# Attention kernel: schedule of score-forming and maxima-transposing jobs on the two-bank PSUM ring

A Trainium2 kernel in raw Bass, reviewed for correctness before it was run.

## The reference

~~~python
import numpy as np
import jax
import jax.numpy as jnp
def _softmax(x, axis=-1):
    return jax.nn.softmax(x, axis=axis)
def _gelu(x):
    return jax.nn.gelu(x, approximate=True)
def _silu(x):
    return jax.nn.silu(x)
def _sigmoid(x):
    return jax.nn.sigmoid(x)
def _layernorm(x, axis=-1, eps=1e-05):
    m = jnp.mean(x, axis=axis, keepdims=True)
    v = jnp.var(x, axis=axis, keepdims=True)
    return (x - m) / jnp.sqrt(v + eps)
def _scatter_add(tgt, idx, src, axis=0):
    return tgt.at[idx].add(src)
def _segment_sum(src, seg, n):
    return jax.ops.segment_sum(src, seg, n)
kernel_name = 'mk_adaln_d2_jaxref_r8_e24b9f'
def setup_inputs(seed: int=0):
    np.random.seed(seed)
    _w = jnp.asarray
    def _L0_attn_setup():
        import math
        import jax, jax.numpy as jnp
        import numpy as np
        N_HEAD = 16
        def _reference_tuple_inner(x, W_dq, W_uq, W_dkv, W_uk, W_uv, W_o):
            B, T, C = x.shape
            nh = N_HEAD
            hs = C // nh
            kvl = W_dkv.shape[0]
            k_eff = (W_dq.T @ W_uq.T @ W_uk).reshape(nh, hs, kvl)
            v_eff = (W_uv.T @ W_o.T).reshape(kvl, nh, hs).transpose(1, 0, 2)
            c_kv = x @ W_dkv.T
            q = (x @ W_dq.T @ W_uq.T).reshape(B, T, nh, hs).transpose(0, 2, 1, 3)
            q_lat = jnp.einsum('bhtd,hdl->bhtl', q, k_eff)
            attn = jnp.einsum('bhtl,bsl->bhts', q_lat, c_kv) / math.sqrt(hs)
            causal_mask = jnp.triu(jnp.ones((T, T), bool), k=1)
            attn = jnp.where(causal_mask[None, None], -jnp.inf, attn)
            attn = jax.nn.softmax(attn, axis=-1)
            ctx = jnp.einsum('bhts,bsl->bhtl', attn, c_kv)
            y = jnp.einsum('bhtl,hld->bhtd', ctx, v_eff).transpose(0, 2, 1, 3).reshape(B, T, C)
            return (y, c_kv)
        key = jax.random.key(seed)
        ks = jax.random.split(key, 7)
        B, T, C = (4, 256, 128)
        QL, KVL = (32, 32)
        s = 0.02
        return {'x': jax.random.normal(ks[0], (B, T, C), jnp.float32), 'W_dq': jax.random.normal(ks[1], (QL, C), jnp.float32) * s, 'W_uq': jax.random.normal(ks[2], (C, QL), jnp.float32) * s, 'W_dkv': jax.random.normal(ks[3], (KVL, C), jnp.float32) * s, 'W_uk': jax.random.normal(ks[4], (C, KVL), jnp.float32) * s, 'W_uv': jax.random.normal(ks[5], (C, KVL), jnp.float32) * s, 'W_o': jax.random.normal(ks[6], (C, C), jnp.float32) * s}
    _L0_attn_in = _L0_attn_setup()
    def _L0_ffn_setup():
        import jax, jax.numpy as jnp
        import numpy as np
        BLOCK_SIZE = 32
        FP6_E2M3_MAX = 7.5
        def _build_fp6_e2m3_grid():
            vals = set()
            for bits in range(64):
                s = bits >> 5 & 1
                e = bits >> 3 & 3
                m = bits & 7
                v = m / 8.0 if e == 0 else (1.0 + m / 8.0) * 2.0 ** (e - 1)
                vals.add(-v if s else v)
            return np.array(sorted(vals), dtype=np.float32)
        _GRID = jnp.asarray(_build_fp6_e2m3_grid())
        def _nearest_on_grid(x, grid):
            idx = jnp.clip(jnp.searchsorted(grid, x), 0, grid.shape[0] - 1)
            idx_lo = jnp.maximum(idx - 1, 0)
            v_hi = grid[idx]
            v_lo = grid[idx_lo]
            return jnp.where(jnp.abs(x - v_lo) <= jnp.abs(x - v_hi), v_lo, v_hi)
        def _mx_quantize(t, eps=1e-30):
            rows, K = t.shape
            blocks = t.reshape(rows, K // BLOCK_SIZE, BLOCK_SIZE)
            scales = jnp.maximum(jnp.max(jnp.abs(blocks), axis=-1) / FP6_E2M3_MAX, eps)
            q = _nearest_on_grid(blocks / scales[..., None], _GRID)
            return (q, scales)
        key = jax.random.key(seed)
        k1, k2, k3 = jax.random.split(key, 3)
        x = jax.random.normal(k1, (8, 1024, 128), dtype=jnp.float32)
        weight = jax.random.normal(k2, (128, 128), dtype=jnp.float32) * 0.02
        bias = jax.random.normal(k3, (128,), dtype=jnp.float32) * 0.02
        return {'x': x, 'weight': weight, 'bias': bias}
    _L0_ffn_in = _L0_ffn_setup()
    _L0_c = _w((lambda *s: np.random.randn(*s).astype(np.float32) * 0.05)(4, 128))
    _L0_wmod = _w((lambda *s: np.random.randn(*s).astype(np.float32) * 0.05)(128, 6 * 128) * 128 ** (-0.5))
    def _L1_attn_setup():
        import jax, jax.numpy as jnp
        import numpy as np
        H = 16
        def _rope(x, cos, sin):
            xr = x.reshape(*x.shape[:-1], -1, 2)
            re, im = (xr[..., 0], xr[..., 1])
            out_re = re * cos - im * sin
            out_im = re * sin + im * cos
            return jnp.stack([out_re, out_im], axis=-1).reshape(x.shape)
        key = jax.random.key(seed)
        ks = jax.random.split(key, 5)
        B, T, D = (2, 256, 128)
        s = 1.0 / np.sqrt(D)
        return {'embedding_word': jax.random.normal(ks[0], (B, T, D), jnp.float32), 'wq': jax.random.normal(ks[1], (D, D), jnp.float32) * s, 'wk': jax.random.normal(ks[2], (D, D), jnp.float32) * s, 'wv': jax.random.normal(ks[3], (D, D), jnp.float32) * s, 'wo': jax.random.normal(ks[4], (D, D), jnp.float32) * s}
    _L1_attn_in = _L1_attn_setup()
    def _L1_ffn_setup():
        import jax, jax.numpy as jnp
        import numpy as np
        TOPK = 8
        BN_EPS = 1e-05
        key = jax.random.key(seed)
        ks = jax.random.split(key, 5)
        b, n, d = (2, 128, 128)
        h, nk, kd = (8, 32, 128)
        ne = nk * nk
        scale = 0.02
        return {'inputs': jax.random.normal(ks[0], (b, n, d), jnp.float32), 'gamma': jnp.ones((d,), jnp.float32), 'beta': jnp.zeros((d,), jnp.float32), 'w_q': jax.random.normal(ks[1], (2 * h * kd, d), jnp.float32) * scale, 'keys': jax.random.normal(ks[2], (h, nk, 2, kd), jnp.float32) * scale, 'key_in': jax.random.normal(ks[3], (ne, d), jnp.float32) * scale, 'key_out': jax.random.normal(ks[4], (ne, d), jnp.float32) * scale}
    _L1_ffn_in = _L1_ffn_setup()
    _L1_c = _w((lambda *s: np.random.randn(*s).astype(np.float32) * 0.05)(4, 128))
    _L1_wmod = _w((lambda *s: np.random.randn(*s).astype(np.float32) * 0.05)(128, 6 * 128) * 128 ** (-0.5))
    _d = {'L0_attn_x': _L0_attn_in['x'], 'L0_attn_W_dq': _L0_attn_in['W_dq'], 'L0_attn_W_uq': _L0_attn_in['W_uq'], 'L0_attn_W_dkv': _L0_attn_in['W_dkv'], 'L0_attn_W_uk': _L0_attn_in['W_uk'], 'L0_attn_W_uv': _L0_attn_in['W_uv'], 'L0_attn_W_o': _L0_attn_in['W_o'], 'L0_ffn_weight': _L0_ffn_in['weight'], 'L0_ffn_bias': _L0_ffn_in['bias'], 'L0_c': _L0_c, 'L0_wmod': _L0_wmod, 'L1_attn_wq': _L1_attn_in['wq'], 'L1_attn_wk': _L1_attn_in['wk'], 'L1_attn_wv': _L1_attn_in['wv'], 'L1_attn_wo': _L1_attn_in['wo'], 'L1_ffn_gamma': _L1_ffn_in['gamma'], 'L1_ffn_beta': _L1_ffn_in['beta'], 'L1_ffn_w_q': _L1_ffn_in['w_q'], 'L1_ffn_keys': _L1_ffn_in['keys'], 'L1_ffn_key_in': _L1_ffn_in['key_in'], 'L1_ffn_key_out': _L1_ffn_in['key_out'], 'L1_c': _L1_c, 'L1_wmod': _L1_wmod}
    _x0 = _d['L0_attn_x']
    _d['L0_attn_x'] = jax.random.normal(jax.random.fold_in(jax.random.key(seed), 1), (4, 1024, 128), dtype=_x0.dtype)
    del _x0
    return _d
def reference(L0_attn_x, L0_attn_W_dq, L0_attn_W_uq, L0_attn_W_dkv, L0_attn_W_uk, L0_attn_W_uv, L0_attn_W_o, L0_ffn_weight, L0_ffn_bias, L0_c, L0_wmod, L1_attn_wq, L1_attn_wk, L1_attn_wv, L1_attn_wo, L1_ffn_gamma, L1_ffn_beta, L1_ffn_w_q, L1_ffn_keys, L1_ffn_key_in, L1_ffn_key_out, L1_c, L1_wmod):
    def _L0_attn_ref(x, W_dq, W_uq, W_dkv, W_uk, W_uv, W_o):
        import math
        import jax, jax.numpy as jnp
        import numpy as np
        N_HEAD = 16
        def _reference_tuple_inner(x, W_dq, W_uq, W_dkv, W_uk, W_uv, W_o):
            B, T, C = x.shape
            nh = N_HEAD
            hs = C // nh
            kvl = W_dkv.shape[0]
            k_eff = (W_dq.T @ W_uq.T @ W_uk).reshape(nh, hs, kvl)
            v_eff = (W_uv.T @ W_o.T).reshape(kvl, nh, hs).transpose(1, 0, 2)
            c_kv = x @ W_dkv.T
            q = (x @ W_dq.T @ W_uq.T).reshape(B, T, nh, hs).transpose(0, 2, 1, 3)
            q_lat = jnp.einsum('bhtd,hdl->bhtl', q, k_eff)
            attn = jnp.einsum('bhtl,bsl->bhts', q_lat, c_kv) / math.sqrt(hs)
            causal_mask = jnp.triu(jnp.ones((T, T), bool), k=1)
            attn = jnp.where(causal_mask[None, None], -jnp.inf, attn)
            attn = jax.nn.softmax(attn, axis=-1)
            ctx = jnp.einsum('bhts,bsl->bhtl', attn, c_kv)
            y = jnp.einsum('bhtl,hld->bhtd', ctx, v_eff).transpose(0, 2, 1, 3).reshape(B, T, C)
            return (y, c_kv)
        return _reference_tuple_inner(x, W_dq, W_uq, W_dkv, W_uk, W_uv, W_o)[0]
    def _L0_ffn_ref(x, weight, bias):
        import jax, jax.numpy as jnp
        import numpy as np
        BLOCK_SIZE = 32
        FP6_E2M3_MAX = 7.5
        def _build_fp6_e2m3_grid():
            vals = set()
            for bits in range(64):
                s = bits >> 5 & 1
                e = bits >> 3 & 3
                m = bits & 7
                v = m / 8.0 if e == 0 else (1.0 + m / 8.0) * 2.0 ** (e - 1)
                vals.add(-v if s else v)
            return np.array(sorted(vals), dtype=np.float32)
        _GRID = jnp.asarray(_build_fp6_e2m3_grid())
        def _nearest_on_grid(x, grid):
            idx = jnp.clip(jnp.searchsorted(grid, x), 0, grid.shape[0] - 1)
            idx_lo = jnp.maximum(idx - 1, 0)
            v_hi = grid[idx]
            v_lo = grid[idx_lo]
            return jnp.where(jnp.abs(x - v_lo) <= jnp.abs(x - v_hi), v_lo, v_hi)
        def _mx_quantize(t, eps=1e-30):
            rows, K = t.shape
            blocks = t.reshape(rows, K // BLOCK_SIZE, BLOCK_SIZE)
            scales = jnp.maximum(jnp.max(jnp.abs(blocks), axis=-1) / FP6_E2M3_MAX, eps)
            q = _nearest_on_grid(blocks / scales[..., None], _GRID)
            return (q, scales)
        batch_shape = x.shape[:-1]
        in_features = x.shape[-1]
        x2 = x.astype(jnp.float32).reshape(-1, in_features)
        w2 = weight.astype(jnp.float32)
        xq, xs = _mx_quantize(x2)
        wq, ws = _mx_quantize(w2)
        xd = (xq * xs[..., None]).reshape(x2.shape)
        wd = (wq * ws[..., None]).reshape(w2.shape)
        out = xd @ wd.T + bias
        return out.reshape(*batch_shape, -1)
    def _L1_attn_ref(embedding_word, wq, wk, wv, wo):
        import jax, jax.numpy as jnp
        import numpy as np
        H = 16
        def _rope(x, cos, sin):
            xr = x.reshape(*x.shape[:-1], -1, 2)
            re, im = (xr[..., 0], xr[..., 1])
            out_re = re * cos - im * sin
            out_im = re * sin + im * cos
            return jnp.stack([out_re, out_im], axis=-1).reshape(x.shape)
        x = embedding_word
        B, T, D = x.shape
        dh = D // H
        q = (x @ wq.T).reshape(B, T, H, dh).transpose(0, 2, 1, 3)
        k = (x @ wk.T).reshape(B, T, H, dh).transpose(0, 2, 1, 3)
        v = (x @ wv.T).reshape(B, T, H, dh).transpose(0, 2, 1, 3)
        freqs = 1.0 / 10000.0 ** (jnp.arange(0, dh, 2, dtype=jnp.float32) / dh)
        ang = jnp.arange(T, dtype=jnp.float32)[:, None] * freqs[None, :]
        cos, sin = (jnp.cos(ang), jnp.sin(ang))
        q = _rope(q, cos, sin)
        k = _rope(k, cos, sin)
        scores = jnp.einsum('bhqd,bhkd->bhqk', q, k)
        causal = jnp.triu(jnp.ones((T, T), dtype=bool), k=1)
        scores = jnp.where(causal, -jnp.inf, scores)
        weights = jax.nn.softmax(scores / jnp.sqrt(jnp.float32(dh)), axis=-1)
        out = jnp.einsum('bhqk,bhkd->bhqd', weights, v)
        out = out.transpose(0, 2, 1, 3).reshape(B, T, D)
        return out @ wo.T
    def _L1_ffn_ref(inputs, gamma, beta, w_q, keys, key_in, key_out):
        import jax, jax.numpy as jnp
        import numpy as np
        TOPK = 8
        BN_EPS = 1e-05
        b, n, d = inputs.shape
        h, nk, _, kd = keys.shape
        k = TOPK
        x = inputs.reshape(b * n, d)
        mu = jnp.mean(x, axis=0)
        var = jnp.mean(jnp.square(x - mu), axis=0)
        xn = (x - mu) * jax.lax.rsqrt(var + BN_EPS) * gamma + beta
        q = (xn @ w_q.T).reshape(b, n, 2, h, kd).transpose(2, 0, 1, 3, 4)
        sim = jnp.einsum('pbnhd,hkpd->pbnhk', q, keys)
        s, i = jax.lax.top_k(sim, k)
        sx, sy = (s[0], s[1])
        ix, iy = (i[0], i[1])
        all_scores = (sx[..., :, None] + sy[..., None, :]).reshape(b, n, h, k * k)
        all_idx = (ix[..., :, None] * nk + iy[..., None, :]).reshape(b, n, h, k * k)
        scores, pk = jax.lax.top_k(all_scores, k)
        idx = jnp.take_along_axis(all_idx, pk, axis=-1)
        w_down = key_in[idx]
        w_up = key_out[idx]
        o = jnp.einsum('bnd,bnhkd->bnhk', inputs, w_down)
        o = jax.nn.gelu(o, approximate=False) * jax.nn.softmax(scores, axis=-1)
        return jnp.einsum('bnhk,bnhkd->bnd', o, w_up)
    x = L0_attn_x
    mod = (_silu(L0_c) @ L0_wmod).reshape(L0_c.shape[0], 6, 1, -1)
    sa, ca, ga, sb, cb, gb = (mod[:, 0], mod[:, 1], mod[:, 2], mod[:, 3], mod[:, 4], mod[:, 5])
    ga = (2 * (ga >= 0) - 1) * jnp.maximum(jnp.abs(ga), 0.25)
    gb = (2 * (gb >= 0) - 1) * jnp.maximum(jnp.abs(gb), 0.25)
    h = _layernorm(x, axis=-1) * (1 + ca) + sa
    x = x + ga * _L0_attn_ref(h, L0_attn_W_dq, L0_attn_W_uq, L0_attn_W_dkv, L0_attn_W_uk, L0_attn_W_uv, L0_attn_W_o)
    h = _layernorm(x, axis=-1) * (1 + cb) + sb
    x = x + gb * _L0_ffn_ref(h, L0_ffn_weight, L0_ffn_bias)
    mod = (_silu(L1_c) @ L1_wmod).reshape(L1_c.shape[0], 6, 1, -1)
    sa, ca, ga, sb, cb, gb = (mod[:, 0], mod[:, 1], mod[:, 2], mod[:, 3], mod[:, 4], mod[:, 5])
    ga = (2 * (ga >= 0) - 1) * jnp.maximum(jnp.abs(ga), 0.25)
    gb = (2 * (gb >= 0) - 1) * jnp.maximum(jnp.abs(gb), 0.25)
    h = _layernorm(x, axis=-1) * (1 + ca) + sa
    x = x + ga * _L1_attn_ref(h, L1_attn_wq, L1_attn_wk, L1_attn_wv, L1_attn_wo)
    h = _layernorm(x, axis=-1) * (1 + cb) + sb
    x = x + gb * _L1_ffn_ref(h, L1_ffn_gamma, L1_ffn_beta, L1_ffn_w_q, L1_ffn_keys, L1_ffn_key_in, L1_ffn_key_out)
    return x
_drawn_inputs = setup_inputs
def setup_inputs(seed=0):
    import zlib
    import numpy as np
    out = dict(_drawn_inputs(seed))
    spreads = {'L1_ffn_gamma': (1.0, 0.6), 'L1_ffn_beta': (0.0, 0.8)}
    factors = {'L0_attn_W_dq': 8.0,
     'L0_attn_W_uq': 8.0,
     'L0_attn_W_dkv': 8.0,
     'L0_attn_W_uk': 8.0,
     'L0_attn_W_uv': 8.0,
     'L0_attn_W_o': 8.0,
     'L0_ffn_bias': 8.0,
     'L1_ffn_w_q': 8.0,
     'L1_ffn_keys': 8.0,
     'L1_ffn_key_in': 8.0,
     'L1_ffn_key_out': 8.0}
    for name, (base, spread) in spreads.items():
        noise = np.random.default_rng([zlib.crc32(name.encode()), seed]).standard_normal(out[name].shape)
        drawn = base * np.exp(spread * noise) if base else spread * noise
        out[name] = jnp.asarray(drawn.astype(out[name].dtype))
    for name, factor in factors.items():
        out[name] = (out[name] * factor).astype(out[name].dtype)
    return out
~~~

## The kernel before

This version passed the check below.

Parts that the change does not touch are left out, as marked.

~~~python
from contextlib import ExitStack
import numpy as np
import concourse.bass as bass
from concourse import mybir
F32 = mybir.dt.float32
BF16 = mybir.dt.bfloat16
F16 = mybir.dt.float16
U32 = mybir.dt.uint32
ALU = mybir.AluOpType
ACT = mybir.ActivationFunctionType
AX = mybir.AxisListType
P = 128
B, T, C = 4, 1024, 128
TOK = B * T
NT = TOK // P
TB = T // P
CH = 512
NCH = TOK // CH
NH, DH = 16, 8
QH = 4
NG = NH // QH
L = 32
PARTS = 3
KROWS = PARTS * PARTS * DH
KALL = KROWS + PARTS
TWO_ONES = float(np.uint32(0x3F803F80).view(np.float32))
NEG = -1.0e30
EPS = 1e-5
HS, NK, TOPK = 8, 32, 8
NE = NK * NK
EB = NE // P
# ... lines 32 to 38 left out
def setup(nc, ctx, d, k):
    def sb(name, shape, dt=F32):
        return ctx.enter_context(nc.sbuf_tensor(name, shape, dt))
    k.psum = ctx.enter_context(nc.psum_tensor("psum", [P, 8 * CH], F32))
# ... lines 43 to 60 left out
    k.qs = nc.dram_tensor("q_parts", (PARTS, C, TOK), BF16, kind="Internal").ap()
    k.ks = nc.dram_tensor("k_parts", (PARTS, C, TOK), BF16, kind="Internal").ap()
def setup_attention(nc, ctx, k):
    def sb(name, shape, dt=F32):
        return ctx.enter_context(nc.sbuf_tensor(name, shape, dt))
# ... lines 66 to 77 left out
def weights(nc, d, k):
    with ExitStack() as ctx:
        def sb(name, shape, dt=F32):
            return ctx.enter_context(nc.sbuf_tensor(name, shape, dt))
        def sem(name):
            return ctx.enter_context(nc.semaphore(name))
# ... lines 84 to 273 left out
                    link(nc.vector.tensor_scalar(mt[:, :, j, :], gabs[:, :, :], 0.25, None, ALU.max))
                    link(nc.vector.scalar_tensor_tensor(out=mt[:, :, j, :], in0=sg, scalar=-1.0,
                                                        in1=mt[:, :, j, :], op0=ALU.add, op1=ALU.mult))
                nc.vector.tensor_scalar(k.mod_t[:, :, :, 2, :], k.mod_t[:, :, :, 2, :], 1.0, None, ALU.add)
                nc.vector.tensor_copy(k.gate[:, :, :].rearrange("p (b u) c -> p b u c", b=B),
                                      bcast(k.mod_t[:, 1, :, 3, :], 2, NCH // B))
def norm_stats(nc, dve, k, link, var_ready, rstd_ready):
    with dve.Fori(0, NT) as n:
        last = nc.vector.bn_stats(k.stats[:, bass.ds(n, 1), :].rearrange("p a s -> p (a s)"),
                                  k.X[:, bass.ds(n, 1), :].rearrange("p a c -> p (a c)"))
        last.then_inc(link.sem, 1)
    link.count += NT
    dve.wait_ge(link.sem, link.count)
    mean = [k.stats[:, :, 1], k.stats[:, :, 4]]
    m2 = [k.stats[:, :, 2], k.stats[:, :, 5]]
    nc.vector.tensor_tensor(k.tmp[:, 0, :], mean[0], mean[1], ALU.add)
    nc.vector.tensor_tensor(k.tmp[:, 1, :], mean[0], mean[1], ALU.subtract)
    link(nc.vector.tensor_tensor(k.tmp[:, 2, :], m2[0], m2[1], ALU.add))
    nc.vector.tensor_scalar(k.mean[:, :], k.tmp[:, 0, :], 0.5, None, ALU.mult)
    nc.vector.tensor_tensor(k.tmp[:, 3, :], k.tmp[:, 1, :], k.tmp[:, 1, :], ALU.mult)
    link(nc.vector.tensor_scalar(k.tmp[:, 2, :], k.tmp[:, 2, :], 1.0 / C, EPS, ALU.mult, ALU.add))
    nc.vector.scalar_tensor_tensor(out=k.tmp[:, 0, :], in0=k.tmp[:, 3, :], scalar=0.25, in1=k.tmp[:, 2, :],
                                   op0=ALU.mult, op1=ALU.add).then_inc(var_ready, 1)
    dve.wait_ge(rstd_ready, 1)
def norm_root(nc, pool, k, var_ready, rstd_ready):
    pool.wait_ge(var_ready, 1)
    nc.gpsimd.tensor_tensor(k.rstd[:, :], k.tmp[:, 0, :], k.half[:, :], ALU.pow).then_inc(rstd_ready, 1)
def each(engine, n, body):
    body(0, True, False)
    with engine.Fori(1, n - 1) as i:
        body(i, False, False)
    return body(n - 1, False, True)
class Chain:
    def __init__(self, engine, sem):
        self.engine, self.sem, self.count = engine, sem, 0
    def __call__(self, ins):
        self.count += 1
        ins.then_inc(self.sem, 1)
        self.engine.wait_ge(self.sem, self.count)
def normalise(nc, dve, k, out, tile, rows=CH // P):
    for j in range(rows):
        last = nc.vector.tensor_scalar(out[:, j, :], k.X[:, bass.ds(tile + j, 1), :].rearrange("p a c -> p (a c)"),
                                       k.mean[:, bass.ds(tile + j, 1)], k.rstd[:, bass.ds(tile + j, 1)],
                                       ALU.subtract, ALU.mult)
    return last
def project(nc, d, k, layer):
    with ExitStack() as ctx:
        def sb(name, shape, dt=F32):
            return ctx.enter_context(nc.sbuf_tensor(f"{name}_{layer}", shape, dt))
        def sem(name):
            return ctx.enter_context(nc.semaphore(f"{name}_{layer}"))
        rope = layer == 1
        xn = [sb(f"xn{u}", [P, CH // P, C]) for u in range(2)]
        ht = [sb(f"ht{u}", [P, CH]) for u in range(2)]
        parts = [[sb(f"parts{u}{w}", [P, PARTS, CH], BF16) for w in range(2)] for u in range(2)]
        rest = [[sb(f"rest{u}{w}", [P, CH]) for w in range(2)] for u in range(2)]
        if rope:
            trig = sb("trig", [P, 2, T])
            turn = [sb(f"turn{w}", [P, 3, CH]) for w in range(2)]
        chain = sem("p_chain")
        trig_in = sem("p_trig")
        var_ready, rstd_ready = sem("p_var"), sem("p_rstd")
        xn_ready, xt_ready, h_ready = sem("p_xn"), sem("p_xt"), sem("p_h")
        proj_done = sem("p_proj")
        hi_ready = sem("p_hi")
        act_free = sem("p_act_free")
        dve_free = sem("p_dve_free")
        rest_ready = sem("p_rest")
        full_ready = sem("p_full")
        mid_ready = sem("p_mid")
        held = sem("p_held")
        parts_ready = sem("p_parts")
        stored = [[sem(f"p_stored{u}{w}") for w in range(2)] for u in range(2)]
        bank_q, bank_r, bank_v = (k.bank[2], k.bank[4]), (k.bank[3], k.bank[5]), k.bank[6]
        weights_qk = ([k.w_q1[:, 0, :], k.w_k1[:, 0, :]] if rope else [k.w_q0[:, :], k.w_k0[:, :]])
        weight_v = k.w_v1 if rope else k.w_v0
        with nc.Block() as block:
            @block.sync
            def _(sp):
                if rope:
                    sp.dma_start(trig[:, :, :], d["trig"]).then_inc(trig_in, 16)
                with sp.Fori(0, NCH // 2) as it:
                    for u in range(2):
                        for w, scratch in enumerate((k.qs, k.ks)):
                            sp.wait_ge(parts_ready, 4 * it + (2 * u + w + 1))
                            sp.dma_start(scratch[:, :, bass.ds((2 * it + u) * CH, CH)].rearrange("a c t -> c a t"),
                                         parts[u][w][:, :, :]).then_inc(stored[u][w], 16)
                for u in range(2):
                    for w in range(2):
                        sp.wait_ge(stored[u][w], 16 * (NCH // 2))
            @block.vector
            def _(dve):
                norm_stats(nc, dve, k, Chain(dve, chain), var_ready, rstd_ready)
                if rope:
                    dve.wait_ge(trig_in, 16)
                for u in range(2):
                    normalise(nc, dve, k, xn[u], u * (CH // P)).then_inc(xn_ready, 1)
                def pair(it, first, last):
                    for u in range(2):
                        dve.wait_ge(proj_done, 2 * it + (u + 1))
                        if rope:
                            for w in range(2):
                                if not (first and u == 0):
                                    dve.wait_ge(hi_ready, 4 * it + (2 * u + w - 1))
                                nc.vector.tensor_tensor(turn[w][:, 0, :], bank_q[w],
                                                        trig[:, 0, u * CH:(u + 1) * CH], ALU.mult)
                                nc.vector.tensor_tensor(turn[w][:, 1, :], bank_r[w],
                                                        trig[:, 1, u * CH:(u + 1) * CH], ALU.mult).then_inc(dve_free, 1)
                            for w in range(2):
                                dve.wait_ge(dve_free, 4 * it + (2 * u + w + 1))
                                nc.vector.tensor_tensor(turn[w][:, 2, :], turn[w][:, 0, :], turn[w][:, 1, :],
                                                        ALU.add).then_inc(full_ready, 1)
                        for w in range(2):
                            dve.wait_ge(hi_ready, 4 * it + (2 * u + w + 1))
                            if not first:
                                dve.wait_ge(parts_ready, 4 * it + (2 * u + w - 3))
                            source = turn[w][:, 2, :] if rope else bank_q[w]
                            ins = nc.vector.tensor_tensor(rest[u][w][:, :], source, parts[u][w][:, 0, :], ALU.subtract)
                            ins.then_inc(rest_ready, 1)
                        if not last:
                            dve.wait_ge(xt_ready, 2 * it + (u + 1))
                            normalise(nc, dve, k, xn[u], (2 * it + (u + 2)) * (CH // P)).then_inc(xn_ready, 1)
                each(dve, NCH // 2, pair)
            @block.tensor
            def _(pe):
                def pair(it, first, last):
                    for u in range(2):
                        pe.wait_ge(xn_ready, 2 * it + (u + 1))
                        if not first:
                            pe.wait_ge(h_ready, 2 * it + (u - 1))
                        for j in range(CH // P):
                            ins = nc.tensor.transpose(k.bank[u][:, j * P:(j + 1) * P], xn[u][:, j, :], k.ident[:, :])
                        ins.then_inc(xt_ready, 1)
                        pe.wait_ge(h_ready, 2 * it + (u + 1))
                        if not (first and u == 0):
                            pe.wait_ge(act_free, 2 * it + u)
                            pe.wait_ge(dve_free if rope else rest_ready, 4 * it + 2 * u)
                        for w in range(2):
                            nc.tensor.matmul(bank_q[w], weights_qk[w], ht[u][:, :], start=True, stop=True)
                            if rope:
                                nc.tensor.matmul(bank_r[w], (k.w_q1, k.w_k1)[w][:, 1, :], ht[u][:, :],
                                                 start=True, stop=True)
                        for j in range(CH // P):
                            ins = nc.tensor.matmul(bank_v[:, j * C:(j + 1) * C], ht[u][:, j * P:(j + 1) * P],
                                                   weight_v[:, :], start=True, stop=True)
                        ins.then_inc(proj_done, 1)
                each(pe, NCH // 2, pair)
            @block.scalar
            def _(act):
                def pair(it, first, last):
                    for u in range(2):
                        act.wait_ge(xt_ready, 2 * it + (u + 1))
                        if not first:
                            act.wait_ge(proj_done, 2 * it + (u - 1))
                        act.sem_inc(held, 1)
                        nc.scalar.activation(ht[u][:, :], k.bank[u], ACT.Identity,
                                             bias=k.mod_c[:, layer, 0, bass.ds(it, 1)],
                                             scale=k.mod_c[:, layer, 1, bass.ds(it, 1)]).then_inc(h_ready, 1)
                        act.wait_ge(proj_done, 2 * it + (u + 1))
                        for w in range(2):
                            if rope:
                                act.wait_ge(full_ready, 4 * it + (2 * u + w + 1))
                            if not first:
                                act.wait_ge(stored[u][w], 16 * it)
                            nc.scalar.activation(parts[u][w][:, 0, :], turn[w][:, 2, :] if rope else bank_q[w],
                                                 ACT.Copy).then_inc(hi_ready, 1)
                        nc.scalar.activation(k.V[:, bass.ds((2 * it + u) * (CH // P), CH // P), :],
                                             bank_v.rearrange("p (n c) -> p n c", c=C), ACT.Copy).then_inc(act_free, 1)
                        for w in range(2):
                            act.wait_ge(rest_ready, 4 * it + (2 * u + w + 1))
                            nc.scalar.activation(parts[u][w][:, 1, :], rest[u][w][:, :], ACT.Copy).then_inc(mid_ready, 1)
                each(act, NCH // 2, pair)
            @block.gpsimd
            def _(pool):
                norm_root(nc, pool, k, var_ready, rstd_ready)
                def pair(it, first, last):
                    for u in range(2):
                        for w in range(2):
                            pool.wait_ge(mid_ready, 4 * it + (2 * u + w + 1))
                            nc.gpsimd.tensor_tensor(parts[u][w][:, 2, :], rest[u][w][:, :], parts[u][w][:, 1, :],
                                                    ALU.subtract).then_inc(parts_ready, 1)
                each(pool, NCH // 2, pair)
PIECES = [(h, max(1, CH // w) if w <= CH // 2 else 1, t, k0, w)
          for t in range(TB)
          for k0, w in [(0, min(CH, (t + 1) * P))] + ([(CH, (t + 1) * P - CH)] if (t + 1) * P > CH else [])
          for h in range(0, QH, max(1, CH // w) if w <= CH // 2 else 1)]
HALF = TB // 2
STEPS = [([(0, 0)], 0)] + [([(TB - j, 0), (j, j * P)], 0) for j in range(1, HALF)] + [([(HALF, HALF * P)], HALF * P)]
NS = len(STEPS)
SHARES = [[(key, c0, c1) for key, col in parts
           for c0, c1 in ((col, min(col + T - key * P, CH)), (max(col, CH), col + T - key * P)) if c0 < c1]
          for parts, _ in STEPS]
RING = 2
JOBS = 2 + len(PIECES) + 1
FIRST_JOBS = len(PIECES) + 1
PBUF = 2 * QH
EARLY = 15
FORM_SLOTS = 19
AHEAD = 4
LEAD = 2
TURN_SLOT = 15
def pieces_at(slot):
    a, b = (min(len(PIECES), max(0, -(-len(PIECES) * (slot + AHEAD + i) // FORM_SLOTS))) for i in range(2))
    return range(a, b)
def ring_job(n):
    return n + (2 if n >= EARLY else 0)
def attention(nc, k, layer):
    with ExitStack() as ctx:
        def sb(name, shape, dt=F32):
            return ctx.enter_context(nc.sbuf_tensor(f"{name}_{layer}", shape, dt))
        def sem(name):
            return ctx.enter_context(nc.semaphore(f"{name}_{layer}"))
        qop = [sb(f"qop{s}", [P, QH, T], BF16) for s in range(NG)]
        kop = [sb(f"kop{s}", [P, QH, T], BF16) for s in range(NG)]
        vop = [sb(f"vop{s}", [P, TB, QH, 32]) for s in range(2)]
        probs = sb("probs", [P, PBUF, T])
        out_sb = sb("out_sb", [P, T])
        neg_max = sb("neg_max", [P, QH, TB])
        neg_two = sb("neg_two", [P, 2, QH, HALF])
        left = sb("left", [P, QH * TB])
        max_parts = sb("max_parts", [P, PARTS, QH * TB], BF16)
        MAXROWS = PARTS * QH * TB
        max_t = sb("max_t", [MAXROWS, P], BF16)
        recip = sb("recip", [P, 2, TB // 2, QH])
        op_clear = sem("a_op_clear")
        v_clear = sem("a_v_clear")
        loaded = [sem(f"a_loaded{s}") for s in range(NG)]
        v_ready = sem("a_v")
        ring_full = sem("a_ring_full")
        ring_read = sem("a_ring_read")
        small = sem("a_small")
        parts_ready = sem("a_max_parts")
        max_in = sem("a_max_in")
        scored = sem("a_scored")
        exped = sem("a_exped")
        summed = sem("a_summed")
        out_ready = sem("a_out")
        rcp = sem("a_rcp")
        held = sem("a_held")
        score = [k.psum[:, 0:T], k.psum[:, T:2 * T]]
        out_ps = [k.bank[4], k.bank[5]]
        ring = [k.bank[6], k.bank[7]]
        LOADS = 16 * 2 * PARTS * PARTS
        QB = NG
        def job0(it, g):
            return (QB * JOBS) * it + (FIRST_JOBS + JOBS * g), (FIRST_JOBS + JOBS * g) % RING
        with nc.Block() as block:
            @block.sync
            def _(sp):
                def load(batch, g):
                    at = bass.ds(batch * T, T)
                    chans = slice(g * QH * DH, (g + 1) * QH * DH)
                    for i in range(PARTS):
                        for j in range(PARTS):
                            r = PARTS * DH * i + DH * j
                            for op, scratch, part in ((qop, k.qs, i), (kop, k.ks, j)):
                                sp.dma_start(op[g][r:r + DH, :, :],
                                             scratch[part, chans, at].rearrange("(h d) t -> d h t", d=DH)
                                             ).then_inc(loaded[g], 16)
                def store_max(done, g):
                    sp.wait_ge(ring_read, done)
                    sp.dma_start(qop[g][KROWS:KALL, :, :].rearrange("a h (n q) -> a (h n) q", q=P),
                                 max_t[:, :]).then_inc(max_in, 16)
                for g in range(NG - 1):
                    sp.wait_ge(op_clear, g + 1)
                    load(0, g)
                sp.wait_ge(op_clear, NG)
                store_max(FIRST_JOBS, 0)
                def batch(it, last):
                    for g in range(NG):
                        if g == 0 or not last:
                            sp.wait_ge(summed, (QB * NS) * it + (NS * g + 2))
                            sp.sem_inc(held, 1)
                            load(it + (g + NG - 1) // NG, (g + NG - 1) % NG)
                        if g < NG - 1 or not last:
                            store_max(job0(it, g)[0] + JOBS, (g + 1) % NG)
                with sp.Fori(0, B - 1) as it:
                    batch(it, False)
                batch(B - 1, True)
            @block.gpsimd
            def _(pool):
                pool.wait_ge(v_clear, 1)
                def stage(tile, g, s):
                    src = k.V[:, bass.ds(tile, TB), g * QH * DH:(g + 1) * QH * DH]
                    nc.gpsimd.tensor_copy(vop[s][:, :, :, 0:DH],
                                          src.rearrange("p n (h c) -> p n h c", c=DH)).then_inc(v_ready, 1)
                stage(0, 0, 0)
                def batch(it, last):
                    for g in range(NG):
                        if g < NG - 1 or not last:
                            pool.wait_ge(summed, (QB * NS) * it + (NS * g + 2))
                            pool.sem_inc(held, 1)
                            stage(TB * (it + (g + 1) // NG), (g + 1) % NG, (g + 1) % 2)
                with pool.Fori(0, B - 1) as it:
                    batch(it, False)
                batch(B - 1, True)
            @block.vector
            def _(dve):
                for s in range(NG):
                    nc.vector.memset(kop[s][P // 2:KALL, :, :].rearrange("p h t -> p (h t)").bitcast(F32),
                                     TWO_ONES).then_inc(op_clear, 1)
                for s in range(2):
                    last = nc.vector.memset(vop[s][:, :, :, :], 0.0)
                last.then_inc(v_clear, 1)
                nc.vector.memset(out_sb[:, :], 1.0).then_inc(rcp, 1)
                dve.wait_ge(v_clear, 1)
                for s in range(2):
                    nc.vector.memset(vop[s][:, :, :, DH:DH + 1], 1.0)
                def maxima(quad, job, bank0, first, between=None):
                    for n, (h, heads, t, k0, w) in enumerate(PIECES):
                        if between and n == EARLY:
                            between()
                        at = ring_job(n) if between else n
                        dst = (neg_max[:, h:h + heads, t] if t < HALF
                               else neg_two[:, k0 // CH, h:h + heads, t - HALF])
                        dve.wait_ge(ring_full, job + (at + 1))
                        nc.vector.tensor_reduce(dst, ring[(bank0 + at) % RING][:, 0:heads * w]
                                                .rearrange("p (h k) -> p h k", h=heads), AX.X, ALU.max,
                                                negate=True).then_inc(ring_read, 1)
                    dve.wait_ge(ring_read, job + (at + 1))
                    flat = neg_max[:, :, :].rearrange("p h n -> p (h n)")
                    nc.vector.tensor_tensor(neg_max[:, :, HALF:TB], neg_two[:, 0, :, :], neg_two[:, 1, :, :],
                                            ALU.min).then_inc(small, 1)
                    dve.wait_ge(small, 4 * quad + 1)
                    nc.vector.tensor_copy(max_parts[:, 0, :], flat).then_inc(small, 1)
                    dve.wait_ge(small, 4 * quad + 2)
                    nc.vector.tensor_tensor(left[:, :], flat, max_parts[:, 0, :], ALU.subtract).then_inc(small, 1)
                    dve.wait_ge(small, 4 * quad + 3)
                    nc.vector.tensor_copy(max_parts[:, 1, :], left[:, :]).then_inc(small, 1)
                    dve.wait_ge(small, 4 * quad + 4)
                    nc.vector.tensor_tensor(max_parts[:, 2, :], left[:, :], max_parts[:, 1, :],
                                            ALU.subtract).then_inc(parts_ready, 1)
                    dve.wait_ge(ring_full, job + (at + 2))
                    if not first:
                        dve.wait_ge(max_in, 16 * quad)
                    nc.vector.tensor_copy(max_t[:, :], ring[(bank0 + at + 1) % RING][0:MAXROWS, 0:P // 2]
                                          .bitcast(BF16)).then_inc(ring_read, 1)
                def divide(job, bank0, tile, g, count):
                    for m in range(2):
                        view = ring[(bank0 + m) % RING].rearrange("p (n h c) -> p n h c", n=TB // 2, h=QH)
                        dve.wait_ge(ring_full, job + (m + 1))
                        nc.vector.reciprocal(recip[:, m, :, :], view[:, :, :, DH]).then_inc(rcp, 1)
                        dve.wait_ge(rcp, count + (m + 2))
                        dst = k.Y[:, bass.ds(tile + m * (TB // 2), TB // 2), g * QH * DH:(g + 1) * QH * DH]
                        nc.vector.tensor_tensor(dst.rearrange("p n (h c) -> p n h c", c=DH), view[:, :, :, 0:DH],
                                                bcast(recip[:, m, :, :], 3, DH), ALU.mult).then_inc(ring_read, 1)
                maxima(0, 0, 0, True)
                def batch(it, last):
                    for g in range(NG):
                        job, bank0 = job0(it, g)
                        def divide_last(early):
                            divide(job + early, bank0 + early, TB * it + (TB if g else 0), (g + NG - 1) % NG,
                                   (2 * QB) * it + 2 * g)
                        if g < NG - 1 or not last:
                            maxima(QB * it + (g + 1), job, bank0, False, lambda: divide_last(EARLY))
                        else:
                            divide_last(0)
                with dve.Fori(0, B - 1) as it:
                    batch(it, False)
                batch(B - 1, True)
                job, bank0 = job0(B - 1, NG - 1)
                divide(job + 2, bank0, TB * B, NG - 1, 2 * QB * B)
            @block.scalar
            def _(act):
                act.sem_inc(exped, 2)
                act.sem_inc(out_ready, 1)
                def exp(it, g, n):
                    j, h = n // QH, n % QH
                    lo = STEPS[j][1]
                    n += QH * NS * g
                    act.wait_ge(scored, (QB * NS * QH) * it + (n + 1))
                    if h == 0:
                        act.wait_ge(summed, (QB * NS) * it + (NS * g + j + 1))
                    nc.scalar.activation(probs[:, n % PBUF, lo:T], score[n % 2][:, lo:T], ACT.Exp,
                                         scale=float(DH) ** -0.5).then_inc(exped, 1)
                for n in range(LEAD):
                    exp(0, 0, n)
                def batch(it, last):
                    for g in range(NG):
                        for n in range(LEAD, NS * QH):
                            exp(it, g, n)
                        if g < NG - 1 or not last:
                            for n in range(LEAD):
                                exp(it, g + 1, n)
                        act.wait_ge(summed, (QB * NS) * it + (NS * (g + 1) + 2))
                        early = EARLY if g < NG - 1 or not last else 0
                        act.wait_ge(ring_full, job0(it, g)[0] + (early + 2))
                        nc.scalar.activation(out_sb[:, :], k.psum[:, 2 * T:3 * T], ACT.Copy).then_inc(out_ready, 1)
                with act.Fori(0, B - 1) as it:
                    batch(it, False)
                batch(B - 1, True)
            @block.tensor
            def _(pe):
                def form(g, piece, job, bank, first):
                    h, heads, t, k0, w = piece
                    if not first:
                        pe.wait_ge(ring_read, job - 1)
                    for i in range(heads):
                        dst = ring[bank][:, i * w:(i + 1) * w]
                        diag = k0 <= t * P < k0 + w
                        last = nc.tensor.matmul(dst, qop[g][0:KROWS, h + i, t * P:(t + 1) * P],
# ... lines 675 to 742 left out
                def slot(it, g, n, left):
# ... lines 744 to 754 left out
                    if n == QH - 1 and not left:
                        turn_outs(it, g, job, bank0, 0)
                    if n == TURN_SLOT and left:
                        turn_max(QB * it + g + 1, job + (JOBS - 1), (bank0 + JOBS - 1) % RING)
                pe.sem_inc(summed, 2)
# ... lines 760 to 784 left out
def block_linear(nc, k):
    BLK = 32
    NB = C // BLK
    FP6_MAX, TINY = 7.5, 1e-30
    STEP = 0.125
    MAGIC = 1.5 * 2 ** 23 * STEP
    with ExitStack() as ctx:
        def sb(name, shape, dt=F32):
            return ctx.enter_context(nc.sbuf_tensor(name, shape, dt))
        def sem(name):
            return ctx.enter_context(nc.semaphore(name))
# ... lines 796 to 927 left out
def project_out(nc, k):
    with ExitStack() as ctx:
        def sb(name, shape, dt=F32):
            return ctx.enter_context(nc.sbuf_tensor(name, shape, dt))
        def sem(name):
            return ctx.enter_context(nc.semaphore(name))
# ... lines 934 to 937 left out
        R = CH // P
# ... lines 939 to 982 left out
def trig_table():
# ... lines 984 to 986 left out
    chan = np.tile(np.repeat(both, 2, axis=2), (1, 1, NH))
    return np.ascontiguousarray(chan.transpose(2, 0, 1))
def expert_input(nc, k, h3_t, affine):
    with ExitStack() as ctx:
        def sb(name, shape, dt=F32):
            return ctx.enter_context(nc.sbuf_tensor(name, shape, dt))
        def sem(name):
            return ctx.enter_context(nc.semaphore(name))
# ... lines 995 to 1053 left out
def experts(nc, d, k, h3_t, affine):
    R = CH // P
    HALVES = 2
    COLS = CH // HALVES
    ROWS = HS * TOPK
    LIST = R * HS
    PICKS = LIST * TOPK
    V = HALVES * EB
    SCOL = CH // V
    SB = COLS // SCOL
    SCALE = 1024.0
    X_BANK, S_BANK, T_BANK, O_BANK, Y_BANK = 0, 1, 3, 5, 7
    with ExitStack() as ctx:
        def sb(name, shape, dt=F32):
            return ctx.enter_context(nc.sbuf_tensor(name, shape, dt))
        def sem(name):
            return ctx.enter_context(nc.semaphore(name))
# ... lines 1071 to 1092 left out
        S = [sb(f"x_S{u}", [P, HALVES, EB, SCOL]) for u in range(2)]
# ... lines 1094 to 1416 left out
def program(nc, d):
    with ExitStack() as ctx:
# ... lines 1419 to 1429 left out
        h3_t = ctx.enter_context(nc.sbuf_tensor("h3_t", [P, TOK], F32))
        affine = ctx.enter_context(nc.sbuf_tensor("affine", [P, 2], F32))
        expert_input(nc, k, h3_t, affine)
        experts(nc, d, k, h3_t, affine)
def kernel(**inputs):
# ... lines 1435 to 1439 left out
    d = {name: nc.dram_tensor(name, array.shape, mybir.dt.from_np(array.dtype), kind="ExternalInput").ap()
         for name, array in arrays.items()}
    d["out"] = nc.dram_tensor("out", (B, T, C), F32, kind="ExternalOutput").ap()
# ... lines 1443 to 1445 left out
~~~

## The change

The attention phase interleaves extra TensorE work with the main score and sum steps. For each group of four heads, 38 score pieces are formed ahead so that VectorE can take row maxima. The maxima, split into three bf16 parts, are then transposed on TensorE and stored as extra contraction rows of the query operand. The change runs that transpose one slot later, giving VectorE more time to finish the last reductions and the split before TensorE needs them.

~~~diff
--- before.py
+++ after.py
@@ -470,9 +470,9 @@
 EARLY = 15
 FORM_SLOTS = 19
 AHEAD = 4
 LEAD = 2
-TURN_SLOT = 15
+TURN_SLOT = 16
 def pieces_at(slot):
     a, b = (min(len(PIECES), max(0, -(-len(PIECES) * (slot + AHEAD + i) // FORM_SLOTS))) for i in range(2))
     return range(a, b)
 def ring_job(n):
~~~

## The check

The check is the build for the chip, then a run in the instruction-level simulator with its race detector on. The run must end, and the outputs must be finite and agree with the reference within bounds. The ways it can end:

A. it passes
B. a data race: two accesses to the same memory (SBUF, PSUM or DRAM) that nothing orders, a PSUM bank conflict among them
C. a semaphore race: a wait that different increments can meet, or an increment or clear that is not ordered with a wait and can change what the wait sees
D. deadlock or hang: instructions wait on each other for ever, whether the build finds the cycle, the simulator stops, or the run times out
E. NaN or inf turns up in an output or on the way
F. wrong values: finite, but they differ from the reference by more than the check allows
G. a read of memory that was never written or still holds another tile's data, or an access out of bounds
H. the build refuses the kernel: no space, an operand or instruction that the hardware rules do not allow, or a check of the builder such as low-precision accumulation
I. the chip stops the program with an error

## The review, before the run

Part of the TensorE block is elided, so the slot plan has to be rebuilt from its constants.

**Slot plan.** `PIECES` has 1+2+4+4+5+6+8+8 = 38 entries, so `JOBS` = 41 and `FIRST_JOBS` = 39. `NS` = 5 and `QH` = 4 give 20 slots per group, n = 0..19. With `FORM_SLOTS` = 19 and `AHEAD` = 4, `pieces_at(s)` is exactly `range(2*(s+4), 2*(s+5))`, clipped. Pieces therefore occupy slots -4..14.

Slots -4..-1 must be slots 16..19 of the preceding group. The clip `max(0, ...)` fits a call such as `pieces_at(n - NS*QH)` on every slot. Nineteen form slots plus one turn slot fill the 20, and slot 15 was the only empty one.

**Job order on the ring (least trust).** Let `job` be `job0(it, g)[0]`. Two output turns and 38 pieces are job+0..job+39. `turn_max` is `job + (JOBS - 1)` = job+40. The following group's pieces 0 and 1 are job+41 and job+42.

At n = 16 those two pieces are due. The visible `if n == TURN_SLOT and left:` is the last statement of `slot`, after the elided lines that should hold the `form` calls. The issue order then becomes 41, 42, 40, while every count assumes 40, 41, 42.

- `form` 41 waits `ring_read >= job+40`. VectorE reaches this once it has reduced the last piece, so there is no block.
- `form` 41 raises `ring_full` from job+40 to job+41.
- VectorE, in `maxima`, has at = `ring_job(37)` = 39 and waits `ring_full >= job + (at + 2)` = job+41. The wrong job satisfies this wait.
- VectorE copies `ring[(bank0 + at + 1) % RING][0:MAXROWS, 0:P // 2].bitcast(BF16)` into `max_t`. That bank still holds job+38, which is piece 36: fp32 scores of query block 7.
- The copy raises `ring_read` to job+41. This releases `form` 42 into that same bank.
- `turn_max` then overwrites part of piece 1. `ring_full` ends at job+43 and the counts realign.

**Consequence.** The copied fp32 words are read as bf16 pairs. The low halves are mantissa noise: 96 × 64 = 6144 values, about 1 in 256 with an all-ones exponent, and many others enormous.

`store_max` waits only for `ring_read`, so it sends these values to `qop[g][KROWS:KALL]`. The matching `kop` rows are ones, so they are added to the scores. `ACT.Exp` then gives inf or NaN, and `reciprocal` and the multiply carry NaN into `k.Y`. An ordinary error in the maximum would cancel in softmax; this garbage does not. Group 0 of batch 0 uses the prologue's maxima, so the first damage is in group 1.

**Data races.** The wrong order is still fully synchronised. `form` 42 and the later transpose write the bank only after the `max_t` copy's increment. Piece 1 is read only at `ring_full >= job+43`, after `turn_max`. TensorE completes matmuls in program order (the Trainium skill, "TensorE: Matmul & The Clock Gate"), so the counts arrive in issue order. `max_parts` is rewritten only after later pieces' `ring_full`, hence after `turn_max`.

**Semaphore races.** `ring_full` has one producing engine and `ring_read` one, so no competing increments were found.

**Deadlock.** `parts_ready` is raised before the `max_t` wait, so `turn_max` does not starve. `form` 42 needs job+41 reads, which the early copy supplies. A hang would need a different elided wait.

**Safe.** The output turns and ScalarE's wait at `early + 2` come earlier in the job sequence. The group with no next-next pieces has nothing in slots 16..19, so its later turn is harmless. Shapes, dtypes, SBUF space and initialisation are unchanged. The stale PSUM bytes were written, so this is not an unwritten read.

**What would make it pass.** The elided code would have to issue the ahead pieces after `turn_max` within slot 16. The visible statement order argues against that.

Chances: A 9%, B 7%, C 3%, D 9%, E 57%, F 12%, G 1%, H 1%, I 1%.

Forecast: E.

## The result

The version produced NaN or inf.

~~~text
NonfiniteError: psum has 22 nan elements, 0.17903645833333331%
~~~

## The repair

A later version passed the same check. Against the failing version:

~~~diff
--- before.py
+++ after.py
@@ -461,21 +461,21 @@
 STEPS = [([(0, 0)], 0)] + [([(TB - j, 0), (j, j * P)], 0) for j in range(1, HALF)] + [([(HALF, HALF * P)], HALF * P)]
 NS = len(STEPS)
 SHARES = [[(key, c0, c1) for key, col in parts
            for c0, c1 in ((col, min(col + T - key * P, CH)), (max(col, CH), col + T - key * P)) if c0 < c1]
           for parts, _ in STEPS]
 RING = 2
 JOBS = 2 + len(PIECES) + 1
 FIRST_JOBS = len(PIECES) + 1
 PBUF = 2 * QH
-EARLY = 15
-FORM_SLOTS = 19
-AHEAD = 4
+EARLY = 12
+FORM_SLOTS = 16
+AHEAD = 1
 LEAD = 2
 TURN_SLOT = 16
 def pieces_at(slot):
     a, b = (min(len(PIECES), max(0, -(-len(PIECES) * (slot + AHEAD + i) // FORM_SLOTS))) for i in range(2))
     return range(a, b)
 def ring_job(n):
     return n + (2 if n >= EARLY else 0)
 def attention(nc, k, layer):
     with ExitStack() as ctx:
~~~

## Why

The fault is the pairing of `TURN_SLOT = 16` with `AHEAD = 4` and `FORM_SLOTS = 19`. A group has `NS` × `QH` = 20 slots, numbered 0 to 19. With these constants `pieces_at` forms two pieces per slot, in slots -4 to 14 relative to the group concerned. The negative slots are slots 16 to 19 of the group before. Slot 15 was therefore the only slot with no piece in it, the last groups of the run aside. Moving the turn to slot 16 puts it where pieces 0 and 1 of the following set are due.

The ring protocol identifies a job only by its number. Let `job` be `job0(it, g)[0]`. The turn is `job + (JOBS - 1)`, that is job+40, and the two pieces are job+41 and job+42. If the forms of slot 16 are issued first, events run as follows:

1. VectorE reduces job+39 and raises `ring_read` to job+40. That satisfies the `pe.wait_ge(ring_read, job - 1)` of the piece numbered job+41.
2. That piece completes and raises `ring_full` from job+40 to job+41.
3. VectorE waits at `dve.wait_ge(ring_full, job + (at + 2))` with at = 39, which is job+41. The wrong job meets the wait.
4. VectorE copies from the bank of job+40. Job+38 was the last job there: piece 36, fp32 scores 512 columns wide. The copy reads `ring[(bank0 + at + 1) % RING][0:MAXROWS, 0:P // 2]` as bf16.

The message fits this copy in both its figures. 22 elements at 0.17903645833333331% means an operand of 12288 elements. `MAXROWS` is 3 × 4 × 8 = 96, and 96 partitions × 128 bf16 is 12288. Half of those, 6144, are low halves of fp32 words. About one in 256 such patterns has an all-ones exponent, which gives about 24, nearly all of them NaN. The tool reports 22. So the run appears to stop on the PSUM operand of the `max_t` copy, before any `Exp` of the scores that the copied values would enter.

The repair leaves `TURN_SLOT = 16` and moves the forms away from it:

- `AHEAD = 1` confines the look-ahead to slot 19.
- `FORM_SLOTS = 16` packs the 38 pieces into slots -1 to 14. Slots 15 to 18 are then empty, so the turn at 16 follows every piece of its own set and precedes every piece of the next.

Both lines are needed. `AHEAD = 1` with 19 form slots would put pieces 36 and 37 in slot 17, after the turn. `FORM_SLOTS = 16` with `AHEAD = 4` would still form pieces 0 to 2 in slot 16. Neither combination was run.

The turn has a slot free of pieces when FORM_SLOTS - AHEAD ≤ TURN_SLOT < 20 - AHEAD. That allowed only 15 before and allows 15 to 18 after. If forms come before the turn within a slot, slot 14 would keep the issue order as well, under either plan. The repair is a cure, because issue order agrees with job numbers again. The smaller cure is `TURN_SLOT = 15`, which is the version that passed before.

`EARLY = 12` moves the place of the two output turns in the job sequence. It does not touch the collision with the maxima turn. It equals the number of pieces formed by the end of slot 3 under the new plan.

Three things are not settled. The body of `slot` that issues the forms is left out, so forms before turn is inferred from the visible last statement and from the message. The message does not say which group or batch stopped. Whether the repair would pass with `EARLY` left at 15 was not run.

## On a chip

Yes: by the code's own counts, VectorE would also copy score bits into `max_t` on a chip, and they would be stored into the query operand and added to scores that go through `Exp`, so wrong or non-finite outputs are to be expected. The copy itself is an ordinary read with nothing in the protocol to stop it. This rests on the code; no chip run is shown.

## The review in hindsight

The review was right. The step that decided it was counting the slots: "slot 15 was the only empty one". It then gave the jobs numbers and saw that "The wrong job satisfies this wait." It named the copy, the stale bank and the bf16 reading. Its estimate of "6144 values, about 1 in 256" gives about 24 non-finite elements, against the 22 reported.

There is one small gap. It followed the damage on to `ACT.Exp`, `reciprocal` and `k.Y`, and did not say that the read by the copy itself would be the first place to report NaN. The message names psum, and 12288 elements is the size of the copy's own operand. Some of the bad values were already non-finite at the read, which the review's own figure implied.

## What to carry to other kernels

When semaphores count jobs without naming them, a consumer takes whichever job completes next, so issue order must equal job-number order. After changing any slot constant, tabulate which jobs fall in each slot, with the look-ahead for the next trip included, and check that the moved job still lies between its numbered neighbours. When a tool gives both a count and a percentage, divide them: the operand's size can identify the instruction.
